# A change to a kernel

A Trainium2 kernel in raw Bass. Each change is traced through the code before it is run; then its result is given, and at the end why.

## The inputs

From the reference program:

~~~python
kernel_name = 'mk_cond_resid_d4_seqx_r4_c012d0'
~~~

The reference program's inputs, by name, type and shape:

~~~text
x: float32 [64, 64, 512]
itok_B_0_15: int32 [64]
itok_B_0_6: int32 [64]
itok_Bx257_0_4111: int32 [64, 257]
itok_B_37_3939: int32 [64]
itok_B_0_7: int32 [64]
fside_8xS_0: float32 [8, 64]
L0_cond_W: float32 [16, 512, 512]
L0_cond_b: float32 [16, 512]
L1_cond_W: float32 [512, 512]
L1_cond_A: float32 [8, 16, 512]
L1_cond_Bm: float32 [8, 512, 16]
L1_cond_scalings: float32 [8]
L2_cond_Wq: float32 [512, 512]
L2_cond_Wk: float32 [256, 512]
L2_cond_Wv: float32 [256, 512]
L2_cond_Wo: float32 [512, 512]
L2_cond_q_norm_scale: float32 [64]
L2_cond_k_norm_scale: float32 [64]
L2_cond_k_blocks: float32 [4112, 4, 16, 64]
L2_cond_v_blocks: float32 [4112, 4, 16, 64]
L3_cond_weights: float32 [8, 64, 64]
~~~

## The kernel

This version passes the check below. Parts that the changes do not touch are left out, as marked.

~~~python
import concourse.bass as bass
from concourse import mybir
from contextlib import ExitStack
F32 = mybir.dt.float32
F32R = mybir.dt.float32r
I32 = mybir.dt.int32
ALU = mybir.AluOpType
ACT = mybir.ActivationFunctionType
AX = mybir.AxisListType
NB, T, D = 64, 64, 512
P = 128
DC = D // P
NP = NB // 2
NE, NA, RANK, NS = 16, 8, 16, 8
H, G, HD = 8, 4, 64
GP = G // 2
BLK, NSLOT, NBLK = 16, 257, 4112
WIN = 256
NK = WIN + T
KVD = 2 * G * HD
WSLOT = (WIN + T) // BLK + 1
WHALF = (WSLOT + 1) // 2
NWIN = 254
RUNS = T // BLK + 1
NRUN = NB * RUNS
REAL_COLS = (0, 12, 12 + RUNS * BLK, 12 + RUNS * BLK + NRUN, 13 + RUNS * BLK + NRUN)
REALS = REAL_COLS[4] + 2 * HD
PREP_STEP = NP - 22
MERGE_PARTS = 4
ROW_STEP = NP - 5
EPS = 1e-6
NONE = 60000
BIG = float(2.0 ** 100)
NEGLEN = WIN + WSLOT * BLK
BITS = 9
PAIR = 2
ROWLEN = NK + 2 ** BITS
KV_SLOTS = 8
KV_AHEAD = 2
KV_EARLY = 4
PACE = 3
PV_INCS = 1
WARM, WARM_X, WARM_T, WARM_Q, WARM_KEYS = 9, 6, 6, 24, 26
OWN = P
XT0 = 4 * DC * D
ROT0 = XT0 + 2 * DC * P
TAB0 = ROT0 + 3 * 12 * HD
CS0 = TAB0 + 2 * 2 * 4 * 32
def build(nc, a):
    ctx = ExitStack()
    with ctx:
        def sb(name, shape, dt=F32, scope=ctx):
            return scope.enter_context(nc.sbuf_tensor(name, shape, dt))
        def sem(name):
            return ctx.enter_context(nc.semaphore(name))
        old_pairs = a["kvrows"].rearrange("(q r) n -> q (r n)", r=PAIR)
        new_rows = nc.dram_tensor("new_rows", (NB * T, KVD), F32).ap()
        x2_dram = nc.dram_tensor("x2_dram", (NP, P, D), F32).ap()
        q_dram = nc.dram_tensor("q_dram", (NB, P, GP * P), F32).ap()
        writer = nc.dram_tensor("writer", (NBLK, BLK), I32).ap()
        tok_dram = nc.dram_tensor("tok_dram", (NB, RUNS * BLK), F32).ap()
        blk_dram = nc.dram_tensor("blk_dram", (NB, RUNS), F32).ap()
# ... lines 63 to 85 left out
        same = sb("same", [P, 3, NRUN])
# ... lines 87 to 123 left out
        with ExitStack() as first:
# ... lines 125 to 129 left out
            x1t_hi, x1t_lo, x2t_hi, x2t_lo = (sb(n, [P, DC, P], F32R, first) for n in ("x1t_hi", "x1t_lo", "x2t_hi", "x2t_lo"))
        q_in = sb("q_in", [P, 4, GP, P])
        wo_hi, wo_lo = (sb(n, [P, DC, D], F32R) for n in ("wo_hi", "wo_lo"))
        kt = sb("kt", [P, 2, GP, T + NK])
        big = sb("big", [P, 2 * 2 * G * NK])
        sm = big[:, 0:2 * G * NK].rearrange("p (s g n) -> p s g n", s=2, g=G)
        prob = big[:, 2 * G * NK:].rearrange("p (s n) -> p s n", s=2)
        mask = sb("mask", [P, 2, T + NK])
        neg_max = sb("neg_max", [P, 2, G])
        row_sum = sb("row_sum", [P, 2, G])
        recip = sb("recip", [P, 2, G])
        pt = sb("pt", [P, 2, 2, 2, P])
        pt2 = sb("pt2", [P, 2, P])
        ot_hi, ot_lo = (sb(n, [P, 2, DC, P], F32R) for n in ("ot_hi", "ot_lo"))
        x2_in, x3, x4 = x_in, bias_in, x1
        bd = sb("bd", [P, 2, P])
        sbias = sb("sbias", [P, 2, 1])
        ps = [ctx.enter_context(nc.psum_tensor(f"ps{i}", [P, 512], F32)) for i in range(8)]
        ps_l0, ps_t2, ps_t3, ps_t1, ps_q, ps_kv, ps_la, ps_l1 = ps
        ps_s, ps_kt, ps_pt, ps_pt2, ps_o, ps_x = ps[0:2], ps[2], ps[3:5], ps[5], ps[6], ps[7]
        ps_last, ps_mix = ps[0:2], ps[2:4]
        ld_ids, ld_small, ld_ident, ld_la, ld_w1, ld_lb, ld_wq, ld_wkv, ld_late, ld_wo = (sem(n) for n in (
            "ld_ids", "ld_small", "ld_ident", "ld_la", "ld_w1", "ld_lb", "ld_wq", "ld_wkv", "ld_late", "ld_wo"))
        cols_i, win_idx_ready, win_loaded = sem("cols_i"), sem("win_idx_ready"), sem("win_loaded")
        dv = sem("dv")
        pool_set, gains_ready = sem("pool_set"), sem("gains_ready")
        runs_stored, runs_loaded, none_stored = sem("runs_stored"), sem("runs_loaded"), sem("none_stored")
        merged_ready, writer_stored, table_loaded = sem("merged_ready"), sem("writer_stored"), sem("table_loaded")
        rows_ready, idx_t, idx_ready = sem("rows_ready"), sem("idx_t"), sem("idx_ready")
        ld_in = [sem(f"ld_in{i}") for i in range(2)]
        ld_xt = [sem(f"ld_xt{i}") for i in range(2)]
        ld_w0 = [sem(f"ld_w0{i}") for i in range(4)]
        ld_first, ld_rope = sem("ld_first"), sem("ld_rope")
        l0_done, t1_done, la_done, h_done = sem("l0_done"), sem("t1_done"), sem("la_done"), sem("h_done")
        t2_done, qkv_done, t3_done = sem("t2_done"), sem("qkv_done"), sem("t3_done")
        x1_ready, xam_ready, x2_ready = sem("x1_ready"), sem("xam_ready"), sem("x2_ready")
        ss_ready, ab_ready = sem("ss_ready"), sem("ab_ready")
        wo_hi_ready, wo_lo_ready, othi_ready = sem("wo_hi_ready"), sem("wo_lo_ready"), sem("othi_ready")
        w_hi_ready, w1_lo_ready, wqkv_lo_ready = sem("w_hi_ready"), sem("w1_lo_ready"), sem("wqkv_lo_ready")
        x1hi_ready, x1lo_ready, x2hi_ready, x2lo_ready = (sem(n) for n in ("x1hi_ready", "x1lo_ready", "x2hi_ready", "x2lo_ready"))
        x1t_ready, qt_ready, sqv_ready = sem("x1t_ready"), sem("qt_ready"), sem("sqv_ready")
        xb_ready, tab_ready, rms_a, rms_ready = sem("xb_ready"), sem("tab_ready"), sem("rms_a"), sem("rms_ready")
        rot_sum, rot_ready = sem("rot_sum"), sem("rot_ready")
        kv_done, sqk_ready, v_ready, k_last, q_last = (sem(n) for n in ("kv_done", "sqk_ready", "v_ready", "k_last", "q_last"))
        st_x2 = [sem(f"st_x2{i}") for i in range(2)]
        st_kv = [sem(f"st_kv{i}") for i in range(2)]
        st_q = [sem(f"st_q{i}") for i in range(2)]
        ld_q = [sem(f"ld_q{i}") for i in range(4)]
        ld_pair = [sem(f"ld_pair{i}") for i in range(2)]
        g_old = [sem(f"g_old{i}") for i in range(KV_SLOTS)]
        g_new = [sem(f"g_new{i}") for i in range(KV_SLOTS)]
        s_done, kt_done, pt_done, pv_done = sem("s_done"), sem("kt_done"), sem("pt_done"), sem("pv_done")
        wo_done, l3_done = sem("wo_done"), sem("l3_done")
        ld_mask = sem("ld_mask")
        mask_ready, sm_ready, recip_ready = sem("mask_ready"), sem("sm_ready"), sem("recip_ready")
        pt0_ready, pt1_ready, pt2_ready, ot_ready = sem("pt0_ready"), sem("pt1_ready"), sem("pt2_ready"), sem("ot_ready")
        x3_ready, x4_ready = sem("x3_ready"), sem("x4_ready")
        e_ready, kt_ready, prob_ready = sem("e_ready"), sem("kt_ready"), sem("prob_ready")
        st_out = [sem(f"st_out{i}") for i in range(2)]
        SMALL_DMAS = 2
        IN_DMAS = 5
        TOK_PARTS = 4
        PAIR_DMAS = 5
        def loop(eng, step, slots, first, end, last):
            for n in range(first):
                step(n, n // slots, n % slots)
            with eng.Fori(first // slots, last // slots) as j:
                for s in range(slots):
                    step(j * slots + s, j, s)
            for n in range(last, end):
                step(n, n // slots, n % slots)
        COLUMN_PARTS, WHOLE = ((0, D // 2), (D // 2, D)), ((0, D),)
        def is_last(pair):
            return isinstance(pair, int) and pair == NP - 1
        def on(n, lag, count):
            return not isinstance(n, int) or 0 <= n - lag < count
        def wait(eng, semaphore, value):
            if not isinstance(value, int) or value > 0:
                eng.wait_ge(semaphore, value)
        waits_passed = {"pool": sem("pool_waits_passed"), "dve": sem("dve_waits_passed")}
        def wait_alone(eng, name, semaphore, value):
            wait(eng, semaphore, value)
            if not isinstance(value, int):
                eng.sem_inc(waits_passed[name], 1)
        block = ctx.enter_context(nc.Block())
        @block.sync
        def _(sp):
# ... lines 217 to 304 left out
            for s in range(2):
                sp.dma_start(mask[:, s, 0:T], a["own"]).then_inc(ld_mask, 16)
                sp.dma_start(mask[:, s, NK:], a["own"]).then_inc(ld_mask, 16)
            def load_queries(b, s):
                wait(sp, s_done, b * G - 3 * G if not isinstance(b, int) or b >= 4 else 0)
                if isinstance(b, int) and b == NB - 2:
                    sp.wait_ge(st_q[1], NP // 2 * 16)
                sp.dma_start(q_in[:, s, :, :].rearrange("p g m -> p (g m)"),
                             q_dram[bass.ds(b, 1)].rearrange("o p n -> (o p) n")).then_inc(ld_q[s], 16)
            for b in range(2):
                load_queries(b, b)
            def phase_two(b, j, s):
                if on(b, -2, NB):
                    load_queries(b + 2, (s + 2) % 4)
                if s % 2 == 0 and on(b, 6, NB):
                    k, t = (b // 2 if isinstance(b, int) else j * 2 + s // 2) - 3, 1 - s // 2
                    for i, (n0, n1) in enumerate(COLUMN_PARTS if is_last(k) else WHOLE):
                        sp.wait_ge(x4_ready, k + 1 + i)
                        sp.dma_start(a["out"][bass.ds(k, 1), :, n0:n1].rearrange("o p d -> (o p) d"), x4[:, t, n0:n1]).then_inc(st_out[t], 16)
                if s % 2 == 0 and on(b, 2, NB):
                    k, t = (b // 2 if isinstance(b, int) else j * 2 + s // 2) - 1, 1 - s // 2
# ... lines 326 to 334 left out
            for t in range(2):
                sp.wait_ge(st_out[t], (NP // 2 + (len(COLUMN_PARTS) - 1 if t == (NP - 1) % 2 else 0)) * 16)
                sp.wait_ge(st_kv[t], NP // 2 * 16)
            sp.wait_ge(writer_stored, 48)
            sp.wait_ge(none_stored, 16)
        @block.gpsimd
        def _(pool):
# ... lines 342 to 347 left out
            def store_writers():
                pool.wait_ge(none_stored, 16)
                pool.wait_ge(merged_ready, 1)
                for m in range(3):
                    n = P if m < 2 else NB
                    pool.indirect_dma_start(out=writer, out_offset=bass.IndirectOffsetOnAxis(ap=wr_idx[0:n, m:m + 1], axis=0),
                                            in_=merged_i[0:n, m, :], in_offset=None,
                                            bounds_check=NBLK - 1, oob_is_err=False).then_inc(writer_stored, 16)
            def load_writers(w0, w1):
                pool.wait_ge(writer_stored, 48)
                pool.wait_ge(cols_i, 1)
                for w in range(w0, min(w1, WHALF)):
                    pool.indirect_dma_start(out=table_i[:, w, :], out_offset=None, in_=writer,
                                            in_offset=bass.IndirectOffsetOnAxis(ap=win_both[:, w:w + 1], axis=0)).then_inc(
                                                table_loaded, 16)
            def sum_x_bias(k, j, s):
                pool.wait_ge(ld_in[s], IN_DMAS * 16 * (j + 1) - (2 * 16 if isinstance(s, int) and s == 0 else 0))
                nc.gpsimd.tensor_tensor(xb[:, s, :], x_in[:, s, :], bias_in[:, s, :], ALU.add).then_inc(xb_ready, 1)
            SIDE = {PREP_STEP + 3 * MERGE_PARTS: store_writers}
# ... lines 367 to 398 left out
            def gather_old(b):
                s = b % KV_SLOTS
                if b >= KV_SLOTS:
                    pool.wait_ge(pv_done, PV_INCS * (b - KV_SLOTS + 1))
                if s == ROT0 // (3 * KVD) and b < KV_SLOTS:
                    pool.wait_ge(q_last, 1)
                n = b - KV_AHEAD - PACE + 1
                if n >= 0:
                    pool.wait_ge(s_done, G * n + 2)
                pool.indirect_dma_start(out=kv[:, s, 0:PAIR, :].rearrange("p c n -> p (c n)"), out_offset=None, in_=old_pairs,
                                        in_offset=bass.IndirectOffsetOnAxis(ap=idx[:, b, 0:1], axis=0)).then_inc(g_old[s], 16)
            def gather_first():
                pool.wait_ge(idx_ready, 1)
                pool.wait_ge(l0_done, NP)
                for b in range(KV_EARLY):
                    gather_old(b)
            SIDE[NP - 1] = gather_first
            loop(pool, phase_one, 2, 4, NP + 1, PREP_STEP)
            def last_pow(g0, g1, count):
                t = (NP - 1) % 2
                pool.wait_ge(ss_ready, count)
                nc.gpsimd.tensor_tensor(rms[:, t, g0:g1], ss[:, t, g0:g1], neg_half[:, g0:g1], ALU.pow).then_inc(rms_ready, 1)
# ... lines 421 to 427 left out
            def gather_new(b):
                s = b % KV_SLOTS
                n = b - PACE
                if n == 0:
                    pool.wait_ge(s_done, G)
                if n > 0:
                    pool.wait_ge(pt_done, 3 * n)
                pool.indirect_dma_start(out=kv[0:OWN, s, 2, :], out_offset=None, in_=new_rows,
                                        in_offset=bass.IndirectOffsetOnAxis(ap=idx[0:OWN, b, 3:4], axis=0)).then_inc(g_new[s], 16)
                pool.wait_ge(g_old[s], 16 * (b // KV_SLOTS + 1))
                for c in range(2):
                    if n >= 0 and c == 0:
                        pool.wait_ge(kt_done, 2 * n + 4)
                    if n == -1 and c == 1:
                        pool.wait_ge(s_done, 1)
                    if n >= 0 and c == 1:
                        pool.wait_ge(prob_ready, G * n + 2)
# ... lines 445 to 455 left out
        def _(pe):
            def keep_warm(count):
                for _ in range(count):
                    nc.tensor.transpose(ps_l0[:, 0:P], ident[:, :], ident[:, :])
            def warm_up(count):
                for _ in range(count):
                    nc.tensor.matmul(ps_l1[:, 0:P], none_i[:, 0:P].bitcast(F32), none_i[:, P:2 * P].bitcast(F32), start=True, stop=True)
            def experts(k, j, s):
# ... lines 464 to 472 left out
                for c in range(DC):
# ... lines 474 to 476 left out
                    for h in range(2):
                        last = nc.tensor.matmul(ps_l0[T * h:T * h + T, :], xt[:, s, c, T * h:T * h + T],
                                                w0[:, 2 * s + h, c * D:(c + 1) * D], start=(c == 0), stop=(c == DC - 1))
                last.then_inc(l0_done, 1)
                if isinstance(k, int) and k == 0:
                    warm_up(WARM_X)
            def transpose_x2(k, r):
                pe.wait_ge(x2_ready, k)
                wait(pe, x2lo_ready, k - 1)
                for c in range(DC):
                    last = nc.tensor.transpose(ps_t2[:, c * P:(c + 1) * P], x2[:, r, c * P:(c + 1) * P], ident[:, :])
                last.then_inc(t2_done, 1)
            def project_inputs(k):
                if isinstance(k, int) and k == NP:
# ... lines 491 to 493 left out
                    for ps_out, n0, done in ((ps_kv, D, kv_done), (ps_q, 0, qkv_done)):
                        for x_part, w_part in ((x2t_hi, wqkv_hi), (x2t_hi, wqkv_lo), (x2t_lo, wqkv_hi)):
                            if x_part is x2t_lo:
                                pe.wait_ge(x2lo_ready, k)
                            for c in range(DC):
                                last = nc.tensor.matmul(ps_out[:, :], x_part[:, c, :], w_part[:, c, n0:n0 + D],
                                                        start=(c == 0 and x_part is x2t_hi and w_part is wqkv_hi),
                                                        stop=(c == DC - 1 and x_part is x2t_lo))
                        last.then_inc(done, 1)
                elif on(k, 1, NP):
                    pe.wait_ge(x2hi_ready, k)
# ... lines 505 to 516 left out
                    for ps_out, n0 in ((ps_q, 0), (ps_kv, D)):
# ... lines 518 to 521 left out
                        for c in range(DC):
                            last = nc.tensor.matmul(ps_out[:, :], x2t_hi[:, c, :], wqkv_lo[:, c, n0:n0 + D], start=False, stop=(c == DC - 1))
                    last.then_inc(qkv_done, 1)
            def transpose_queries(k, s):
                if isinstance(k, int) and k == NP + 1:
                    pe.wait_ge(q_last, 1)
                else:
                    pe.wait_ge(rot_ready, k - 1)
                wait(pe, qt_ready, k - 2)
                for c in range(DC):
                    last = nc.tensor.transpose(ps_t3[:, c * P:(c + 1) * P], q_rot[:, s, c * P:(c + 1) * P], ident[:, :])
                last.then_inc(t3_done, 1)
            def phase_one(k, j, s):
                r = 1 - s
# ... lines 536 to 544 left out
                if isinstance(k, int) and k == NP - 1:
                    pe.wait_ge(rows_ready, 1)
                    pe.wait_ge(xam_ready, NP - 1)
                    for c in range(2):
                        nc.tensor.transpose(ps_la[:, (1 + c) * P:(2 + c) * P], rows[0][:, c:WIN:PAIR], ident[:, :])
                    nc.tensor.transpose(ps_la[:, P + WIN:], rows[0][:, WIN:WIN + P], ident[:, :]).then_inc(idx_t, 1)
                if on(k, 2, NP) and not (isinstance(k, int) and k == NP):
                    transpose_queries(k, s)
                if on(k, 0, NP):
# ... lines 554 to 557 left out
                    for c in range(DC):
                        last = nc.tensor.transpose(ps_t1[:, c * P:(c + 1) * P], x1[:, s, c * P:(c + 1) * P], ident[:, :])
                    last.then_inc(t1_done, 1)
                    if isinstance(k, int) and k == 0:
                        warm_up(WARM_T)
# ... lines 563 to 568 left out
                if on(k, 0, NP):
# ... lines 570 to 575 left out
                    for c in range(DC):
                        last = nc.tensor.matmul(ps_la[:, 0:P], lora_a[:, c, :], x1t[:, c, :], start=(c == 0), stop=(c == DC - 1))
                    last.then_inc(la_done, 1)
                    wait(pe, x2_ready, k)
                    if isinstance(k, int) and k == 0:
# ... lines 581 to 584 left out
                    for x_part, w_part in ((x1t_hi, w1_hi), (x1t_hi, w1_lo), (x1t_lo, w1_hi)):
                        for c in range(DC):
                            nc.tensor.matmul(ps_l1[:, :], x_part[:, c, :], w_part[:, c, :],
                                             start=(c == 0 and x_part is x1t_hi and w_part is w1_hi), stop=False)
                    pe.wait_ge(xam_ready, k + 1)
                    if isinstance(k, int) and k == 0:
                        pe.wait_ge(ld_lb, 16)
                    nc.tensor.matmul(ps_l1[:, :], xam[:, s, :], lora_b[:, :], start=False, stop=True).then_inc(h_done, 1)
            loop(pe, phase_one, 2, 4, NP + 2, NP - 2)
            pe.wait_ge(idx_ready, 1)
# ... lines 595 to 597 left out
            pe.wait_ge(qt_ready, NP)
            own_kt = ps_kt[:, 0:T + NK].rearrange("p (n t) -> p n t", t=T)[:, 0::5, :]
            def transpose_keys(b, j, s, p):
                if p == 0:
                    pe.wait_ge(g_old[s], 16 * (j + 1))
                    pe.wait_ge(g_new[s], 48 * (j + 1))
                wait(pe, kt_ready, 2 * b + p)
                for c in range(2):
                    nc.tensor.transpose(ps_kt[:, T + c * P:T + (c + 1) * P], kv[:, s, c, p * P:(p + 1) * P], ident[:, :])
                last = nc.tensor.transpose(own_kt, kv[:, s, 2, p * P:(p + 1) * P], ident[:, :])
                last.then_inc(kt_done, 1)
            keep_warm(WARM_KEYS)
            for p in range(GP):
                transpose_keys(0, 0, 0, p)
            def phase_two(b, j, s):
                r = (s - 1) % KV_SLOTS
                first_half, second_half = s % 2 == 1 and on(b, 3, NB), s % 2 == 0 and on(b, 4, NB)
                pair = (b // 2 if isinstance(b, int) else j * (KV_SLOTS // 2) + s // 2) - (1 if s % 2 else 2)
                pair_s = (s // 2 + s % 2) % 2
                def scores(g):
                    wait(pe, sm_ready, G * b + g - 1)
                    if g % 2 == 0:
                        pe.wait_ge(kt_ready, 2 * b + g // 2 + 1)
                    if g == 0:
                        pe.wait_ge(ld_q[s % 4], 16 * (j * 2 + s // 4 + 1))
                    r0, k0 = HD * (g % 2), T * (1 - g % 2)
                    nc.tensor.matmul(ps_s[g % 2][:, 0:NK], q_in[r0:r0 + HD, s % 4, g // 2, :], kt[r0:r0 + HD, s % 2, g // 2, k0:k0 + NK],
                                     start=True, stop=True).then_inc(s_done, 1)
                def transpose_probs():
                    for p, copied in ((0, pt0_ready), (1, pt1_ready)):
                        pe.wait_ge(prob_ready, G * b - G + 2 * p + 2)
                        wait(pe, copied, b - 1)
                        for q in range(2):
                            for c in range(2):
                                last = nc.tensor.transpose(ps_pt[p][:, (q * 2 + c) * P:(q * 2 + c + 1) * P],
                                                           prob[:, r % 2, (5 * p + 3 * q + c) * P:(5 * p + 3 * q + c + 1) * P], ident[:, :])
                        last.then_inc(pt_done, 1)
                    wait(pe, pt2_ready, b - 1)
                    for p in range(GP):
                        last = nc.tensor.transpose(ps_pt2[:, p * P:(p + 1) * P], prob[:, r % 2, (5 * p + 2) * P:(5 * p + 3) * P], ident[:, :])
                    last.then_inc(pt_done, 1)
                def values():
                    pe.wait_ge(pt0_ready, b)
                    pe.wait_ge(pt1_ready, b)
                    pe.wait_ge(pt2_ready, b)
                    wait(pe, ot_ready, b - 1)
                    for p in range(GP):
                        for c in range(2):
                            for q in range(2):
                                v0 = G * HD + (2 * p + q) * HD
                                nc.tensor.matmul(ps_o[HD * q:HD * q + HD, p * P:(p + 1) * P], kv[:, r, c, v0:v0 + HD], pt[:, p, q, c, :],
                                                 start=(c == 0 and p == 0), stop=False, skip_group_check=True)
                    for p in range(GP):
                        for q in range(2):
                            v0 = G * HD + (2 * p + q) * HD
                            last = nc.tensor.matmul(ps_o[HD * q:HD * q + HD, p * P:(p + 1) * P], kv[T * q:T * q + T, r, 2, v0:v0 + HD],
                                                    pt2[T * q:T * q + T, p, :], start=False, stop=(p == GP - 1), skip_group_check=True)
                    last.then_inc(pv_done, 1)
                def project(chunks, out, n0=0, n1=D):
                    for c in chunks:
                        for n, (o_part, w_part) in enumerate(((ot_hi, wo_hi), (ot_hi, wo_lo), (ot_lo, wo_hi))):
                            last = nc.tensor.matmul(out[:, n0:n1], o_part[:, pair_s, c, :], w_part[:, c, n0:n1],
                                                    start=(c == 0 and n == 0), stop=(c == DC - 1 and n == 2))
                    return last
                if on(b, 0, NB):
                    scores(0)
                    scores(1)
                if on(b, -1, NB):
                    transpose_keys(b + 1, j + (s == KV_SLOTS - 1), (s + 1) % KV_SLOTS, 0)
                behind_probs = isinstance(b, int) and b == NB
                if second_half and not behind_probs and not is_last(pair):
                    project(range(DC // 2, DC), ps_x).then_inc(wo_done, 1)
                if on(b, 1, NB):
                    transpose_probs()
                if second_half and behind_probs:
                    project(range(DC // 2, DC), ps_x).then_inc(wo_done, 1)
                if on(b, 0, NB):
                    scores(2)
                    scores(3)
                if first_half:
                    pe.wait_ge(ot_ready, 2 * pair + 2)
                    if isinstance(b, int) and b == 3:
                        pe.wait_ge(wo_hi_ready, 1)
                        pe.wait_ge(wo_lo_ready, DC)
                    if is_last(pair):
                        for i, (n0, n1) in enumerate(COLUMN_PARTS):
                            project(range(DC), ps_last[i], n0, n1).then_inc(wo_done, 1)
                    else:
                        wait(pe, x4_ready, pair)
                        project(range(DC // 2), ps_x)
                if on(b, -1, NB):
                    transpose_keys(b + 1, j + (s == KV_SLOTS - 1), (s + 1) % KV_SLOTS, 1)
                if behind_probs:
                    values()
                if second_half:
                    pe.wait_ge(ld_pair[pair_s], PAIR_DMAS * 16 * (j * 2 + s // 4))
                    for i, (n0, n1) in enumerate(COLUMN_PARTS if is_last(pair) else WHOLE):
                        pe.wait_ge(x3_ready, pair + 1 + i)
                        nc.tensor.matmul((ps_mix[i] if is_last(pair) else ps_x)[:, n0:n1], bd[:, pair_s, :], x3[:, pair_s, n0:n1],
                                         start=True, stop=True).then_inc(l3_done, 1)
                if on(b, 1, NB) and not behind_probs:
                    values()
            loop(pe, phase_two, KV_SLOTS, KV_SLOTS, NB + 3, NB - KV_SLOTS)
        @block.scalar
        def _(act):
            act.dma_start(numbers[:, :], a["numbers"]).then_inc(ld_small, 16)
            act.dma_start(reals[:, :], a["reals"]).then_inc(ld_small, 16)
            act.wait_ge(ld_w1, 16)
            nc.scalar.activation(w1_hi[:, :, :], w1_stage, ACT.Copy).then_inc(w_hi_ready, 1)
            def copy_queries(k, j, s):
                act.wait_ge(t3_done, k - 1)
                wait(act, st_q[s], 16 * j - 16)
                nc.scalar.activation(q_t[:, s, :, :, :], ps_t3[:, :].rearrange("p (c h t) -> p h c t", c=DC, h=2),
                                     ACT.Copy).then_inc(qt_ready, 1)
            def store_queries(k, s):
                act.wait_ge(qt_ready, k - 1)
                act.dma_start(q_dram[bass.ds(k * 2 - 4, 2)].rearrange("h p n -> p h n"),
                              q_t[:, s, :, :, :].rearrange("p h c t -> p h (c t)")).then_inc(st_q[s], 16)
            def phase_one(k, j, s):
                r = 1 - s
                if on(k, 1, NP):
                    act.wait_ge(t2_done, k)
                    wait(act, qkv_done, k - 1)
                    nc.scalar.activation(x2t_hi[:, :, :].rearrange("p c t -> p (c t)"), ps_t2[:, :], ACT.Copy).then_inc(x2hi_ready, 1)
                if on(k, 2, NP) and not (isinstance(k, int) and k == NP):
                    copy_queries(k, j, s)
                if on(k, 0, NP):
# ... lines 725 to 758 left out
            phase_one(NP + 1, (NP + 1) // 2, (NP + 1) % 2)
            def copy_keys(b, s, p):
                act.wait_ge(kt_done, 2 * b + p + 1)
                wait(act, s_done, G * b - G if not isinstance(b, int) or b >= 2 else 0)
                nc.scalar.activation(kt[:, s % 2, p, :], ps_kt[:, 0:T + NK], ACT.Copy).then_inc(kt_ready, 1)
            for p in range(GP):
                copy_keys(0, 0, p)
            def phase_two(b, j, s):
                def exps(g):
                    act.wait_ge(sm_ready, G * b + g + 1)
                    wait(act, pt_done, 3 * b - 3)
                    nc.scalar.activation(prob[:, s % 2, g * NK:(g + 1) * NK], sm[:, s % 2, g, :], ACT.Exp, bias=neg_max[:, s % 2, g:g + 1],
                                         scale=-1.0, accum_out=row_sum[:, s % 2, g:g + 1]).then_inc(e_ready, 1)
                def copy_second():
                    act.wait_ge(pt_done, 3 * b - 1)
                    wait(act, pv_done, b - 1)
                    nc.scalar.activation(pt[:, 1, :, :, :].rearrange("p q c t -> p (q c t)"), ps_pt[1][:, :], ACT.Copy).then_inc(pt1_ready, 1)
                def copy_own():
                    act.wait_ge(pt_done, 3 * b)
                    nc.scalar.activation(pt2[:, :, :].rearrange("p q t -> p (q t)"), ps_pt2[:, 0:GP * P], ACT.Copy).then_inc(pt2_ready, 1)
                if on(b, 0, NB):
                    exps(0)
                    exps(1)
                if on(b, -1, NB):
                    copy_keys(b + 1, s + 1, 0)
                if on(b, 1, NB):
                    copy_second()
                    copy_own()
                if on(b, 0, NB):
                    exps(2)
                    exps(3)
                if on(b, -1, NB):
                    copy_keys(b + 1, s + 1, 1)
                if on(b, 1, NB):
                    pair = (b - 1) // 2 if isinstance(b, int) else j * 2 + (s - 1) // 2
                    h = (s - 1) % 2
                    act.wait_ge(pv_done, b)
                    wait(act, wo_done, pair - 1)
                    nc.scalar.activation(ot_hi[:, ((s - 1) % 4) // 2, :, T * h:T * h + T],
                                         ps_o[:, 0:2 * P].rearrange("p (c t) -> p c t", c=2 * GP), ACT.Copy).then_inc(othi_ready, 1)
            loop(act, phase_two, 4, 4, NB + 1, NB - 4)
        @block.vector
        def _(dve):
            chain = [0]
            def link(ins):
                chain[0] += 1
                ins.then_inc(dv, 1)
                dve.wait_ge(dv, chain[0])
            V = nc.vector
# ... lines 808 to 841 left out
            def take_tables():
                dve.wait_ge(win_loaded, 32)
                link(V.tensor_copy(win_f[:, :, :], win_i[:, :, :]))
                link(V.tensor_copy(win_both[NB:P, :], win_i[NB:P, 0, 0:WHALF]))
                link(V.tensor_copy(win_both[0:NB, 0:WSLOT - WHALF], win_i[0:NB, 0, WHALF:]))
                link(V.tensor_copy(win_both[0:NB, WSLOT - WHALF:], win_i[0:NB, 0, WSLOT - 1:]))
                V.tensor_copy(scol[:, 5:6], scol[:, 3:4]).then_inc(cols_i, 1)
                for m in range(3):
                    for h in range(2 if m < 2 else 1):
                        link(V.tensor_copy(run_col[T * h:T * h + T, m:m + 1], win_f[T * h:T * h + T, 1, 2 * m + h:2 * m + h + 1]))
            def merge_runs(m, part):
                n = P if m < 2 else NB
                if part == 0:
                    dve.wait_ge(runs_loaded, (1 + TOK_PARTS) * 16)
                    count_later(m, n)
                for o in range(BLK * part // MERGE_PARTS, BLK * (part + 1) // MERGE_PARTS):
                    link(V.tensor_tensor_reduce(later[0:n, :], same[0:n, m, :], tok_row[0:n, :, o], 1.0, 0.0, ALU.mult, ALU.max,
                                                accum_out=merged[0:n, m, o:o + 1]))
                if part == MERGE_PARTS - 1:
                    name_writers(m, n)
            def count_later(m, n):
                link(V.tensor_scalar(same[0:n, m, :], blk_row[0:n, :], run_col[0:n, m:m + 1], None, ALU.is_equal))
                link(V.scalar_tensor_tensor(later[0:n, :], run_row[0:n, :], fcols[0:n, R0 + m:R0 + m + 1], same[0:n, m, :],
                                            ALU.is_gt, ALU.mult, accum_out=cnt[0:n, m:m + 1]))
            def name_writers(m, n):
                link(V.scalar_tensor_tensor(wr_idx[0:n, m:m + 1], cnt[0:n, m:m + 1], 8192.0, run_col[0:n, m:m + 1], ALU.mult, ALU.add))
                link(V.tensor_scalar(merged2[0:n, m, :], merged[0:n, m, :], 0.0, NONE + 1.0, ALU.is_equal, ALU.mult))
                link(V.scalar_tensor_tensor(merged_i[0:n, m, :], merged[0:n, m, :], -1.0, merged2[0:n, m, :], ALU.add, ALU.add))
                if m == 2:
                    V.tensor_copy(scol[:, 6:7], scol[:, 3:4]).then_inc(merged_ready, 1)
            def make_rows():
                link(V.memset(rows[0][:, NEGLEN:], 0.0))
                link(V.tensor_scalar(win_f[:, 0, :], win_f[:, 0, :], float(BLK), None, ALU.mult))
                link(V.tensor_tensor(rows[0][0:NB, WIN:NEGLEN].rearrange("p (w o) -> p w o", o=BLK),
                                     win_f[0:NB, 0, :].unsqueeze(2).to_broadcast([NB, WSLOT, BLK]),
                                     mrow[0:NB, 0:BLK].unsqueeze(1).to_broadcast([NB, WSLOT, BLK]), ALU.add))
                dve.wait_ge(table_loaded, 16 * WHALF)
                link(V.tensor_copy(rows[0][NB:P, WIN:WIN + WHALF * BLK], table_i[NB:P, :, :].rearrange("p w o -> p (w o)")))
                link(V.tensor_copy(rows[0][NB:P, WIN + WHALF * BLK:NEGLEN],
                                   table_i[0:NB, 0:WSLOT - WHALF, :].rearrange("p w o -> p (w o)")))
                link(V.tensor_copy(rows[0][:, 0:WIN], rows[0][:, WIN:WIN + 1].to_broadcast([P, WIN])))
            def shift_rows(part):
                for i in range(3 * part, min(3 * part + 3, BITS - 1)):
                    n = BITS - 1 - i
                    size = NK + 2 ** n - 1
                    src, dst = rows[i % 2], rows[(i + 1) % 2]
                    link(V.tensor_tensor(shifted[:, 0:size], src[:, 2 ** n:2 ** n + size], src[:, 0:size], ALU.subtract))
                    link(V.scalar_tensor_tensor(dst[:, 0:size], shifted[:, 0:size], bits[:, n:n + 1], src[:, 0:size], ALU.mult, ALU.add))
                if part == 2:
                    link(V.tensor_tensor(shifted[:, 0:T], rows[0][:, WIN - 1:NK - 1], rows[0][:, WIN:NK], ALU.subtract))
                    link(V.scalar_tensor_tensor(rows[0][:, NK:NK + T], shifted[:, 0:T], bits[:, 0:1], rows[0][:, WIN:NK], ALU.mult, ALU.add))
                    V.tensor_copy(rows[0][:, WIN:NK], rows[0][:, NK:NK + T]).then_inc(rows_ready, 1)
            def take_indices():
                dve.wait_ge(idx_t, 1)
                tview = ps_la[:, P:].rearrange("p (c w b) -> p c w b", c=3, w=2)
                V.tensor_scalar(idx[:, :, 0], tview[:, 0, 0, :], 1.0 / PAIR, None, ALU.mult)
                for c in range(PAIR):
                    V.tensor_copy(idx[:, :, 1 + c], tview[:, c, 1, :])
                V.tensor_copy(idx[:, :, 3], tview[:, 2, 1, :]).then_inc(idx_ready, 1)
            def rotate_last(k, r):
# ... lines 902 to 906 left out
                for w, src, g0, n in ((1, ps_kv, 8, 4), (0, ps_q, 0, 8)):
                    g1 = g0 + n
                    dve.wait_ge(sqk_ready if w else sqv_ready, 1 if w else k)
                    link(V.tensor_reduce(ss[:, r, g0:g1], sq[:, g0:g1, :], AX.X, ALU.add))
                    V.tensor_scalar(ss[:, r, g0:g1], ss[:, r, g0:g1], 1.0 / HD, EPS, ALU.mult, ALU.add).then_inc(ss_ready, 1)
# ... lines 912 to 919 left out
                    link(V.tensor_tensor(rot[:, g0:g1, :], rot_a[:, g0:g1, :], rot_b[:, g0:g1, :], ALU.add))
                    dve.wait_ge(rms_ready, k if w else k + 1)
                    out = kv_out[:, r, 0:256] if w else q_rot[:, r, :]
                    V.tensor_tensor(out.rearrange("p (g d) -> p g d", d=HD), rot[:, g0:g1, :],
                                    rms[:, r, g0:g1].unsqueeze(2).to_broadcast([P, n, HD]), ALU.mult).then_inc(k_last if w else q_last, 1)
                V.tensor_copy(scol[:, 7:8], scol[:, 3:4]).then_inc(ab_ready, 1)
            SIDE = {2: take_tables, ROW_STEP: make_rows, NP - 1: take_indices}
# ... lines 927 to 931 left out
            def add_x1(k, s):
                dve.wait_ge(l0_done, k + 1)
                dve.wait_ge(xb_ready, k + 1)
                wait(dve, t1_done, k - 1)
                wait(dve, x2_ready, k - 1)
                V.tensor_tensor(x1[:, s, :], ps_l0[:, :], xb[:, s, :], ALU.add).then_inc(x1_ready, 1)
            def split_x2(k):
                dve.wait_ge(x2hi_ready, k)
                V.tensor_tensor(x2t_lo[:, :, :].rearrange("p c t -> p (c t)"), ps_t2[:, :],
                                x2t_hi[:, :, :].rearrange("p c t -> p (c t)").bitcast(F32), ALU.subtract).then_inc(x2lo_ready, 1)
            def split_inputs(i):
                dve.wait_ge(w_hi_ready, 2 + i)
                V.tensor_tensor(wqkv_lo[:, :, D * i:D * i + D], wqkv_stage[:, :, D * i:D * i + D],
                                wqkv_hi[:, :, D * i:D * i + D].bitcast(F32), ALU.subtract).then_inc(wqkv_lo_ready, 1)
            def phase_one(k, j, s):
# ... lines 947 to 971 left out
                elif on(k, 1, NP):
# ... lines 973 to 979 left out
                    for w, src, g0, n in ((0, ps_q, 0, 8), (1, ps_kv, 8, 4)):
# ... lines 981 to 984 left out
                        V.tensor_tensor(rot_b[:, g0:g0 + n, 0:32], u[:, :, 32:64], t[:, 2, :].unsqueeze(1).to_broadcast([P, n, 32]), ALU.mult)
                        last = V.tensor_tensor(rot_b[:, g0:g0 + n, 32:64], u[:, :, 0:32], t[:, 3, :].unsqueeze(1).to_broadcast([P, n, 32]),
                                               ALU.mult)
                    last.then_inc(ab_ready, 1)
                if on(k, 0, NP):
                    dve.wait_ge(h_done, k + 1)
# ... lines 991 to 994 left out
            def make_mask(b, s):
                wait(dve, sm_ready, G * b - G)
                V.tensor_copy(mask[:, s % 2, NK - 1:NK], beyond[:, bass.ds(b, 1)])
                V.tensor_scalar(mask[:, s % 2, T:NK - 1], iota[:, 0:WIN - 1], first_key[:, bass.ds(b, 1)], BIG,
                                ALU.is_lt, ALU.mult).then_inc(mask_ready, 1)
            dve.wait_ge(ld_late, 16)
            dve.wait_ge(ld_mask, 4 * 16)
            make_mask(0, 0)
            def phase_two(b, j, s):
                def copy_first():
                    dve.wait_ge(pt_done, 3 * b - 2)
                    wait(dve, pv_done, b - 1)
                    V.tensor_copy(pt[:, 0, :, :, :].rearrange("p q c t -> p (q c t)"), ps_pt[0][:, :]).then_inc(pt0_ready, 1)
                def split_outputs():
                    dve.wait_ge(othi_ready, b)
                    h, t = (s - 1) % 2, ((s - 1) % 4) // 2
                    V.tensor_tensor(ot_lo[:, t, :, T * h:T * h + T], ps_o[:, 0:2 * P].rearrange("p (c t) -> p c t", c=2 * GP),
                                    ot_hi[:, t, :, T * h:T * h + T].bitcast(F32), ALU.subtract).then_inc(ot_ready, 1)
                added, finished = s % 2 == 0 and on(b, 4, NB), s % 2 == 1 and on(b, 5, NB)
                pair, pair_s = (b // 2 if isinstance(b, int) else j * 2 + s // 2) - 2, s // 2
                def masked(g):
                    dve.wait_ge(s_done, G * b + g + 1)
                    wait_alone(dve, "dve", e_ready, G * b + g - 2 * G + 1)
                    k0 = T * (1 - g % 2)
                    V.tensor_tensor_reduce(sm[:, s % 2, g, :], ps_s[g % 2][:, 0:NK], mask[:, s % 2, k0:k0 + NK], 1.0, 3.0e38,
                                           ALU.add, ALU.min, accum_out=neg_max[:, s % 2, g:g + 1]).then_inc(sm_ready, 1)
                if on(b, 0, NB):
                    dve.wait_ge(mask_ready, b + 1)
                    masked(0)
                    masked(1)
                if finished:
                    wait(dve, st_out[pair_s], 16 * (j - 1))
                    for i, (n0, n1) in enumerate(COLUMN_PARTS if is_last(pair) else WHOLE):
                        dve.wait_ge(l3_done, pair + 1 + i)
                        dve.wait_ge(x3_ready, pair + 1 + i)
                        V.scalar_tensor_tensor(x4[:, pair_s, n0:n1], (ps_mix[i] if is_last(pair) else ps_x)[:, n0:n1], sbias[:, pair_s, 0:1],
                                               x3[:, pair_s, n0:n1], ALU.add, ALU.add).then_inc(x4_ready, 1)
                if on(b, 1, NB):
                    copy_first()
                if added:
                    dve.wait_ge(ld_pair[pair_s], PAIR_DMAS * 16 * j)
                    for i, (n0, n1) in enumerate(COLUMN_PARTS if is_last(pair) else WHOLE):
                        dve.wait_ge(wo_done, pair + 1 + i)
                        V.tensor_tensor(x3[:, pair_s, n0:n1], (ps_last[i] if is_last(pair) else ps_x)[:, n0:n1], x2_in[:, pair_s, n0:n1],
                                        ALU.add).then_inc(x3_ready, 1)
                if on(b, 0, NB):
                    masked(2)
                    masked(3)
                if on(b, 0, NB):
                    dve.wait_ge(e_ready, G * b + G)
                    wait(dve, prob_ready, G * b - G)
                    V.reciprocal(recip[:, s % 2, :], row_sum[:, s % 2, :]).then_inc(recip_ready, 1)
                    dve.wait_ge(recip_ready, b + 1)
                    for g in range(G):
                        V.tensor_scalar(prob[:, s % 2, g * NK:(g + 1) * NK], prob[:, s % 2, g * NK:(g + 1) * NK], recip[:, s % 2, g:g + 1], None,
                                        ALU.mult).then_inc(prob_ready, 1)
                if on(b, -1, NB):
                    make_mask(b + 1, s + 1)
                if isinstance(b, int) and b < 2:
                    dve.wait_ge(wo_hi_ready, 1)
                    for c in range(2 * b, 2 * b + 2):
                        V.tensor_tensor(wo_lo[:, c, :], wo_stage[:, c, :], wo_hi[:, c, :].bitcast(F32), ALU.subtract).then_inc(wo_lo_ready, 1)
# ... lines 1057 to 1059 left out
def kernel(x, itok_B_0_15, itok_B_0_6, itok_Bx257_0_4111, itok_B_37_3939, itok_B_0_7, fside_8xS_0, L0_cond_W, L0_cond_b,
# ... lines 1061 to 1065 left out
    A = np.ascontiguousarray
# ... lines 1067 to 1071 left out
    windows = np.lib.stride_tricks.sliding_window_view(padded, WSLOT, axis=1)
    wq = np.asarray(L2_cond_Wq).reshape(GP, 2, 2, HD, DC, P).transpose(5, 4, 0, 2, 1, 3)
    wo = np.asarray(L2_cond_Wo).reshape(D, GP, 2, 2, HD).transpose(2, 4, 1, 3, 0)
    kvrows = np.concatenate([np.asarray(t).transpose(0, 2, 1, 3).reshape(NBLK * BLK, G * HD)
                             for t in (L2_cond_k_blocks, L2_cond_v_blocks)], axis=1)
# ... lines 1077 to 1094 left out
    row = np.arange(P)
# ... lines 1096 to 1107 left out
    arrays.update({
# ... lines 1109 to 1115 left out
        "numbers": A(np.concatenate([np.tile(kvl, 2)[:, None], np.broadcast_to(kvl, (P, NB)),
# ... lines 1117 to 1123 left out
    aps = {n: nc.dram_tensor("in_" + n, v.shape, mybir.dt.from_np(v.dtype), kind="ExternalInput").ap() for n, v in arrays.items()}
    aps["out"] = nc.dram_tensor("out", (NP, P, D), F32, kind="ExternalOutput").ap()
# ... lines 1126 to 1129 left out
~~~

## The check

Each version is built for the chip and then run in the instruction-level simulator with its race detector on. The run must end, and the outputs must be finite and agree with the reference within bounds. A version can fail by a data race, a semaphore race, a deadlock, NaN or inf, wrong values, a read of memory that it has not written, or a refusal by the build. The simulator fills memory that was never written with NaN and refuses most reads of bytes that still belong to an earlier tile. The race detector takes semaphore waits and drains, with what follows from them, as order. Queue order serves between TensorE's matmuls and transposes, except in the row-tile case below; on another engine it does not order a compute instruction's write after an earlier compute instruction's read, whatever the distance. It also counts as data races, when nothing orders them, two engines on one PSUM bank and 32-partition quadrant, reads included; two matmuls from different row tiles of one tiling mode into one bank and quadrant; and two Pool instructions in which different Q7 cores both read or both write the same 16 partitions, the cores being counted from each operand's start partition. A wait on an engine's compute instruction covers its earlier compute instructions. Most reads of SBUF or PSUM bytes last written under another tensor's name are refused, padding included.

## Change 1, to the kernel above

~~~diff
--- before.py
+++ after.py
@@ -42,6 +42,8 @@
 PV_INCS = 1
 WARM, WARM_X, WARM_T, WARM_Q, WARM_KEYS = 9, 6, 6, 24, 26
 OWN = P
+BANK = 512
+S0 = (0, 3 * BANK - NK, NK, 3 * BANK - 2 * NK)
 XT0 = 4 * DC * D
 ROT0 = XT0 + 2 * DC * P
 TAB0 = ROT0 + 3 * 12 * HD
@@ -144,9 +146,12 @@
         x2_in, x3, x4 = x_in, bias_in, x1
         bd = sb("bd", [P, 2, P])
         sbias = sb("sbias", [P, 2, 1])
-        ps = [ctx.enter_context(nc.psum_tensor(f"ps{i}", [P, 512], F32)) for i in range(8)]
+        banks = ctx.enter_context(nc.psum_tensor("banks", [P, 8 * BANK], F32))
+        ps = [banks[:, BANK * i:BANK * (i + 1)] for i in range(8)]
         ps_l0, ps_t2, ps_t3, ps_t1, ps_q, ps_kv, ps_la, ps_l1 = ps
-        ps_s, ps_kt, ps_pt, ps_pt2, ps_o, ps_x = ps[0:2], ps[2], ps[3:5], ps[5], ps[6], ps[7]
+        ps_s = [banks[:, n:n + NK] for n in S0]
+        ps_kt, ps_pt, ps_pt2, ps_x = ps[3], ps[4:6], ps[6][:, 0:GP * P], ps[7]
+        ps_o = ps[6][:, GP * P:2 * GP * P]
         ps_last, ps_mix = ps[0:2], ps[2:4]
         ld_ids, ld_small, ld_ident, ld_la, ld_w1, ld_lb, ld_wq, ld_wkv, ld_late, ld_wo = (sem(n) for n in (
             "ld_ids", "ld_small", "ld_ident", "ld_la", "ld_w1", "ld_lb", "ld_wq", "ld_wkv", "ld_late", "ld_wo"))
@@ -178,7 +183,7 @@
         ld_pair = [sem(f"ld_pair{i}") for i in range(2)]
         g_old = [sem(f"g_old{i}") for i in range(KV_SLOTS)]
         g_new = [sem(f"g_new{i}") for i in range(KV_SLOTS)]
-        s_done, kt_done, pt_done, pv_done = sem("s_done"), sem("kt_done"), sem("pt_done"), sem("pv_done")
+        s_shared, s_done, kt_done, pt_done, pv_done = sem("s_shared"), sem("s_done"), sem("kt_done"), sem("pt_done"), sem("pv_done")
         wo_done, l3_done = sem("wo_done"), sem("l3_done")
         ld_mask = sem("ld_mask")
         mask_ready, sm_ready, recip_ready = sem("mask_ready"), sem("sm_ready"), sem("recip_ready")
@@ -614,15 +619,21 @@
                 first_half, second_half = s % 2 == 1 and on(b, 3, NB), s % 2 == 0 and on(b, 4, NB)
                 pair = (b // 2 if isinstance(b, int) else j * (KV_SLOTS // 2) + s // 2) - (1 if s % 2 else 2)
                 pair_s = (s // 2 + s % 2) % 2
-                def scores(g):
-                    wait(pe, sm_ready, G * b + g - 1)
-                    if g % 2 == 0:
-                        pe.wait_ge(kt_ready, 2 * b + g // 2 + 1)
-                    if g == 0:
-                        pe.wait_ge(ld_q[s % 4], 16 * (j * 2 + s // 4 + 1))
-                    r0, k0 = HD * (g % 2), T * (1 - g % 2)
-                    nc.tensor.matmul(ps_s[g % 2][:, 0:NK], q_in[r0:r0 + HD, s % 4, g // 2, :], kt[r0:r0 + HD, s % 2, g // 2, k0:k0 + NK],
-                                     start=True, stop=True).then_inc(s_done, 1)
+                def scores():
+                    pe.wait_ge(ld_q[s % 4], 16 * (j * 2 + s // 4 + 1))
+                    wait(pe, sm_ready, G * b)
+                    pe.wait_ge(kt_ready, 2 * b + 2)
+                    def piece(g, n0, n1):
+                        r0, k0 = HD * (g % 2), T * (1 - g % 2)
+                        return nc.tensor.matmul(banks[:, S0[g] + n0:S0[g] + n1], q_in[r0:r0 + HD, s % 4, g // 2, :],
+                                                kt[r0:r0 + HD, s % 2, g // 2, k0 + n0:k0 + n1], start=True, stop=True)
+                    piece(2, BANK - NK, NK).then_inc(s_shared, 1)
+                    piece(1, 0, NK).then_inc(s_done, 1)
+                    piece(0, 0, NK).then_inc(s_done, 1)
+                    piece(3, P, NK)
+                    piece(2, 0, BANK - NK).then_inc(s_done, 1)
+                    pe.wait_ge(s_shared, b + 1)
+                    piece(3, 0, P).then_inc(s_done, 1)
                 def transpose_probs():
                     for p, copied in ((0, pt0_ready), (1, pt1_ready)):
                         pe.wait_ge(prob_ready, G * b - G + 2 * p + 2)
@@ -633,6 +644,7 @@
                                                            prob[:, r % 2, (5 * p + 3 * q + c) * P:(5 * p + 3 * q + c + 1) * P], ident[:, :])
                         last.then_inc(pt_done, 1)
                     wait(pe, pt2_ready, b - 1)
+                    wait(pe, ot_ready, b - 1)
                     for p in range(GP):
                         last = nc.tensor.transpose(ps_pt2[:, p * P:(p + 1) * P], prob[:, r % 2, (5 * p + 2) * P:(5 * p + 3) * P], ident[:, :])
                     last.then_inc(pt_done, 1)
@@ -660,20 +672,18 @@
                                                     start=(c == 0 and n == 0), stop=(c == DC - 1 and n == 2))
                     return last
                 if on(b, 0, NB):
-                    scores(0)
-                    scores(1)
-                if on(b, -1, NB):
-                    transpose_keys(b + 1, j + (s == KV_SLOTS - 1), (s + 1) % KV_SLOTS, 0)
+                    scores()
                 behind_probs = isinstance(b, int) and b == NB
                 if second_half and not behind_probs and not is_last(pair):
                     project(range(DC // 2, DC), ps_x).then_inc(wo_done, 1)
+                if on(b, -1, NB):
+                    transpose_keys(b + 1, j + (s == KV_SLOTS - 1), (s + 1) % KV_SLOTS, 0)
                 if on(b, 1, NB):
                     transpose_probs()
                 if second_half and behind_probs:
                     project(range(DC // 2, DC), ps_x).then_inc(wo_done, 1)
-                if on(b, 0, NB):
-                    scores(2)
-                    scores(3)
+                if on(b, -1, NB):
+                    transpose_keys(b + 1, j + (s == KV_SLOTS - 1), (s + 1) % KV_SLOTS, 1)
                 if first_half:
                     pe.wait_ge(ot_ready, 2 * pair + 2)
                     if isinstance(b, int) and b == 3:
@@ -685,8 +695,6 @@
                     else:
                         wait(pe, x4_ready, pair)
                         project(range(DC // 2), ps_x)
-                if on(b, -1, NB):
-                    transpose_keys(b + 1, j + (s == KV_SLOTS - 1), (s + 1) % KV_SLOTS, 1)
                 if behind_probs:
                     values()
                 if second_half:
@@ -776,10 +784,13 @@
                 def copy_own():
                     act.wait_ge(pt_done, 3 * b)
                     nc.scalar.activation(pt2[:, :, :].rearrange("p q t -> p (q t)"), ps_pt2[:, 0:GP * P], ACT.Copy).then_inc(pt2_ready, 1)
+                keys_lead = s % 2 == 1
+                if keys_lead and on(b, -1, NB):
+                    copy_keys(b + 1, s + 1, 0)
                 if on(b, 0, NB):
                     exps(0)
                     exps(1)
-                if on(b, -1, NB):
+                if not keys_lead and on(b, -1, NB):
                     copy_keys(b + 1, s + 1, 0)
                 if on(b, 1, NB):
                     copy_second()
@@ -1013,15 +1024,11 @@
                 added, finished = s % 2 == 0 and on(b, 4, NB), s % 2 == 1 and on(b, 5, NB)
                 pair, pair_s = (b // 2 if isinstance(b, int) else j * 2 + s // 2) - 2, s // 2
                 def masked(g):
-                    dve.wait_ge(s_done, G * b + g + 1)
+                    dve.wait_ge(s_done, G * b + G)
                     wait_alone(dve, "dve", e_ready, G * b + g - 2 * G + 1)
                     k0 = T * (1 - g % 2)
-                    V.tensor_tensor_reduce(sm[:, s % 2, g, :], ps_s[g % 2][:, 0:NK], mask[:, s % 2, k0:k0 + NK], 1.0, 3.0e38,
+                    V.tensor_tensor_reduce(sm[:, s % 2, g, :], ps_s[g], mask[:, s % 2, k0:k0 + NK], 1.0, 3.0e38,
                                            ALU.add, ALU.min, accum_out=neg_max[:, s % 2, g:g + 1]).then_inc(sm_ready, 1)
-                if on(b, 0, NB):
-                    dve.wait_ge(mask_ready, b + 1)
-                    masked(0)
-                    masked(1)
                 if finished:
                     wait(dve, st_out[pair_s], 16 * (j - 1))
                     for i, (n0, n1) in enumerate(COLUMN_PARTS if is_last(pair) else WHOLE):
@@ -1029,7 +1036,13 @@
                         dve.wait_ge(x3_ready, pair + 1 + i)
                         V.scalar_tensor_tensor(x4[:, pair_s, n0:n1], (ps_mix[i] if is_last(pair) else ps_x)[:, n0:n1], sbias[:, pair_s, 0:1],
                                                x3[:, pair_s, n0:n1], ALU.add, ALU.add).then_inc(x4_ready, 1)
-                if on(b, 1, NB):
+                if on(b, 0, NB):
+                    dve.wait_ge(mask_ready, b + 1)
+                    masked(0)
+                    masked(1)
+                if s % 2 == 0 and on(b, 0, NB):
+                    masked(2)
+                if s % 2 == 1 and on(b, 1, NB):
                     copy_first()
                 if added:
                     dve.wait_ge(ld_pair[pair_s], PAIR_DMAS * 16 * j)
@@ -1037,8 +1050,11 @@
                         dve.wait_ge(wo_done, pair + 1 + i)
                         V.tensor_tensor(x3[:, pair_s, n0:n1], (ps_last[i] if is_last(pair) else ps_x)[:, n0:n1], x2_in[:, pair_s, n0:n1],
                                         ALU.add).then_inc(x3_ready, 1)
+                if s % 2 == 0 and on(b, 1, NB):
+                    copy_first()
+                if s % 2 == 1 and on(b, 0, NB):
+                    masked(2)
                 if on(b, 0, NB):
-                    masked(2)
                     masked(3)
                 if on(b, 0, NB):
                     dve.wait_ge(e_ready, G * b + G)
~~~

### Trace

1. The hunks, in order.
- `BANK = 512`, and `S0` = (0, 1216, 320, 896) with NK = 320.
- One PSUM tensor `banks` replaces eight. `ps_s[g]` = columns S0[g]..S0[g]+320; `ps_kt` bank 3, `ps_pt` banks 4 and 5, `ps_pt2` bank 6 columns 0..256, `ps_o` bank 6 columns 256..512, `ps_x` bank 7; `ps_last` banks 0, 1; `ps_mix` banks 2, 3.
- New semaphore `s_shared`.
- `scores()` issues six matmuls for all four groups, behind `sm_ready >= 4b` and `kt_ready >= 2b+2`.
- `wait(pe, ot_ready, b - 1)` before the `ps_pt2` transposes.
- TensorE order: scores, project, keys half 0, `transpose_probs`, keys half 1, first-half project.
- ScalarE: `copy_keys(b+1, .., 0)` leads the exps for odd s.
- VectorE: `masked` waits for `s_done >= 4b+4`; `masked`, `copy_first`, `finished` and `added` are reordered.

2. Score layout. g0 is 0..320 (bank 0). g2 is 320..640 (banks 0, 1). g3 is 896..1216 (banks 1, 2). g1 is 1216..1536 (bank 2). The ranges are disjoint. The pieces:
- A `piece(2,192,320)`: 512..640, bank 1, rows 0..64.
- B `piece(1,0,320)`: bank 2, rows 64..128.
- C `piece(0,0,320)`: bank 0, rows 0..64.
- D `piece(3,128,320)`: 1024..1216, bank 2, rows 64..128.
- E `piece(2,0,192)`: 320..512, bank 0, rows 0..64.
- F `piece(3,0,128)`: 896..1024, bank 1, rows 64..128.

Each output lies within one bank. Does a second `start=True` in a bank spoil the first result? The Trainium skill, "PSUM — Partial Sum Buffer", states that it clears written-bits and leaves data, and no score piece accumulates. All 320 columns of every group are written before `masked` reads them.

3. Two row tiles in one bank? Within a trip only bank 1 has both, A and F, and `pe.wait_ge(s_shared, b + 1)` stands between them. Across trips, A of b+1 follows F of b behind `sm_ready >= 4(b+1)`, which follows `s_done >= 4b+4`, F's increment. `s_shared` rises once per trip, and A of b+1 comes after the wait in TensorE's stream, so only one increment can meet it.

4. `s_done` still rises 4 per trip (B, C, E, F), and matmuls complete in program order. The waits at multiples of G in `load_queries`, `copy_keys` and `masked` mean all pieces finished. Pool's `G * n + 2` and `1` waits are pacing (`PACE`), while slot reuse in `gather_old` rests on `pv_done`. The rest of `gather_new` is left out. All increments come from one engine in order.

5. Score banks against VectorE. `masked(0..3)` of trip b start after F. The next writes wait for `sm_ready >= 4b+4`, the last of those reads. The operand `ps_s[2]` spans two banks; whether the builder accepts that is not printed, though multi-bank reads are a trn2 feature.

6. Bank 6, now shared. Writers: `ps_pt2` transposes and `values()`. Readers: `copy_own` and the `ot_hi` copy on ScalarE, `split_outputs` on VectorE.
- Transposes of trip b wait for `ot_ready >= b-1`, the split of trip b-1, which waited for `othi_ready >= b-1`. Both readers of `ps_o` are done.
- `values()` of trip b waits for `pt2_ready >= b`, so `copy_own(b)` is done.
- `copy_own(b)` waits for `pt_done >= 3b`, which follows the split of b-1 through the new wait.
- `split_outputs` of trip b waits for `othi_ready >= b`; ScalarE's copy before it waited for `pv_done >= b`, which follows `copy_own(b)`.
- The transposes come before the `start=(c == 0 and p == 0)` matmuls and none falls inside the group. Each q clears its own two quadrants, so the p=1 columns 384..512 overwrite.
- The `values()` matmuls on `kv[T*q:...]` use two row tiles, but write partitions 0..64 and 64..128, different quadrants. The 128-row transposes are separated from them by the chains above.

The call site of `split_outputs` is among the lines left out.

7. Bank 3, `ps_kt`. `transpose_keys(b+1, p)` waits for `kt_ready >= 2(b+1)+p`. For p=0 that is `copy_keys(b,1)`, for p=1 it is `copy_keys(b+1,0)`: the previous reader each time. Before the loop, bank 3 is phase one's `ps_t1`, and bank 6 is `ps_la`, whose reads by `take_indices` are covered by `pe.wait_ge(idx_ready, 1)`. Readers of `ps_t1` precede the `ps_l1` matmuls of pair 31 by data dependence, in lines left out. `keep_warm` writes bank 0 with full-row transposes before C of trip 0, on the same queue, and is not a second row tile of the 64-row mode.

8. The tail. `ps_last` (banks 0, 1) is written at b=65, pair 31, behind `ot_ready >= 64`, the split of trip 64, which VectorE issues after `masked(3)` of trip 63; a wait on it covers the earlier reads. `ps_mix` (banks 2, 3) at b=66 waits for `x3_ready >= 32`, later still. The last `ps_kt` read, `copy_keys(63,1)`, precedes `scores` of 63 through `kt_ready >= 128`. Nothing overlaps there.

9. A cycle of waits? Even trip, b=4:
- Scores need `sm_ready >= 16` (VectorE trip 3) and `kt_ready >= 10` (ScalarE trip 3).
- VectorE runs `masked(0..2)`, which need `e_ready` from trip 2 only. `added` needs `wo_done >= 1` from the project right after scores.
- Keys(5,0) need `kt_ready >= 10`, already met. `g_new` for batch 5 has n=2: `pt_done >= 6`, `kt_done >= 8`, `prob_ready >= 10`, all from trips up to 2.
- `transpose_probs` needs `prob_ready >= 16` and `ot_ready >= 3`, from trip 3. `copy_first` then gets `pt_done >= 10`.
- Keys(5,1) need `kt_ready >= 11`: ScalarE's `exps(0)`, `exps(1)`, `copy_keys(5,0)`, fed by `masked(0..1)` and `kt_done >= 11`.
- `values()` needs `copy_second` and `copy_own`, which follow directly, and `copy_first`.

Odd trip, b=5: `finished` leads and needs `l3_done >= 1` from TensorE trip 4 and `st_out[0]` at 0. ScalarE's leading `copy_keys(6,0)` needs keys(6,0), issued straight after scores, and `s_done >= 20`. The first-half project needs `x4_ready >= 1` from `finished`. The printed waits all resolve, and trips 0 and 64 drop terms through `on`.

10. `copy_keys` moved early: it writes `kt[:, (s+1)%2, 0, :]`, last read by scores of b-1, covered by `s_done >= 4b`. `make_mask` keeps `sm_ready >= 4(b+1)-4`. `sm` reuse keeps its `e_ready` wait. The removed per-group waits on `sm_ready` and `kt_ready` are replaced by stronger ones.

11. Weighing. No printed access is left unordered, the counts agree with the passing code, and the values are computed from the same operands. The riskiest new accesses are F into bank 1 after A, closed by `pe.wait_ge(s_shared, b + 1)`, and the `ps_pt2` transposes into shared bank 6, closed by `wait(pe, ot_ready, b - 1)`. The remaining risk is a bank conflict at the phase boundary in unprinted lines, then a builder check on grouped or bank-spanning operands. The forecast is a pass.

Verdict before the run: it passes the check (chance of passing: 70 in 100).

### Result

The version passed the check. It also gave the right result on a Trainium2 chip.

## Why change 1 passed

A near version failed with a data race:

~~~text
PsumBankConflict: PSUM bank conflict (core 0): PE WRITE(banks) and the earlier PE WRITE(banks) both use PSUM bank 0, partitions 0-31, and nothing orders them: the earlier instruction is PE instruction #2033 and engine PE is only synchronized with PE instructions through #2029. PSUM collision: two Tensor Engine matmuls from different row tiles (stationary operands at SBUF partitions 0 and 64, tiling mode 64x128) write the same PSUM bank quadrant (partitions 0-127 and 0-127) without ordering. The PE array runs different row tiles of one tiling mode concurrently; on trn2 this is NRT error 1004 (PSUM_COLLISION) at 4 or more fp32 columns per matmul and silently wrong sums at 1-2 columns.
[cut]
~~~

From that version to this one (the hunks that bear on the fault; one other is left out):

~~~diff
--- before.py
+++ after.py
@@ -44,4 +44,5 @@
 OWN = P
 BANK = 512
+S0 = (0, 3 * BANK - NK, NK, 3 * BANK - 2 * NK)
 XT0 = 4 * DC * D
 ROT0 = XT0 + 2 * DC * P
@@ -149,5 +150,5 @@
         ps = [banks[:, BANK * i:BANK * (i + 1)] for i in range(8)]
         ps_l0, ps_t2, ps_t3, ps_t1, ps_q, ps_kv, ps_la, ps_l1 = ps
-        ps_s = banks[:, 0:G * NK].rearrange("p (g n) -> p g n", g=G)
+        ps_s = [banks[:, n:n + NK] for n in S0]
         ps_kt, ps_pt, ps_pt2, ps_x = ps[3], ps[4:6], ps[6][:, 0:GP * P], ps[7]
         ps_o = ps[6][:, GP * P:2 * GP * P]
@@ -183,5 +184,5 @@
         g_old = [sem(f"g_old{i}") for i in range(KV_SLOTS)]
         g_new = [sem(f"g_new{i}") for i in range(KV_SLOTS)]
-        s_done, kt_done, pt_done, pv_done = sem("s_done"), sem("kt_done"), sem("pt_done"), sem("pv_done")
+        s_shared, s_done, kt_done, pt_done, pv_done = sem("s_shared"), sem("s_done"), sem("kt_done"), sem("pt_done"), sem("pv_done")
         wo_done, l3_done = sem("wo_done"), sem("l3_done")
         ld_mask = sem("ld_mask")
@@ -622,13 +623,16 @@
                     pe.wait_ge(ld_q[s % 4], 16 * (j * 2 + s // 4 + 1))
                     wait(pe, sm_ready, G * b)
-                    for g in range(G):
-                        if g % 2 == 0:
-                            pe.wait_ge(kt_ready, 2 * b + g // 2 + 1)
+                    pe.wait_ge(kt_ready, 2 * b + 2)
+                    def piece(g, n0, n1):
                         r0, k0 = HD * (g % 2), T * (1 - g % 2)
-                        cuts = [g * NK] + [n for n in range(BANK, G * NK, BANK) if g * NK < n < (g + 1) * NK] + [(g + 1) * NK]
-                        for n0, n1 in zip(cuts, cuts[1:]):
-                            last = nc.tensor.matmul(banks[:, n0:n1], q_in[r0:r0 + HD, s % 4, g // 2, :],
-                                                    kt[r0:r0 + HD, s % 2, g // 2, k0 + n0 - g * NK:k0 + n1 - g * NK], start=True, stop=True)
-                        last.then_inc(s_done, 1)
+                        return nc.tensor.matmul(banks[:, S0[g] + n0:S0[g] + n1], q_in[r0:r0 + HD, s % 4, g // 2, :],
+                                                kt[r0:r0 + HD, s % 2, g // 2, k0 + n0:k0 + n1], start=True, stop=True)
+                    piece(2, BANK - NK, NK).then_inc(s_shared, 1)
+                    piece(1, 0, NK).then_inc(s_done, 1)
+                    piece(0, 0, NK).then_inc(s_done, 1)
+                    piece(3, P, NK)
+                    piece(2, 0, BANK - NK).then_inc(s_done, 1)
+                    pe.wait_ge(s_shared, b + 1)
+                    piece(3, 0, P).then_inc(s_done, 1)
                 def transpose_probs():
                     for p, copied in ((0, pt0_ready), (1, pt1_ready)):
~~~

The weakest place is the packing of four 320-column score groups into banks 0 to 2, since even groups use the row tile at partition 0 (`r0, k0 = HD * (g % 2), ...`) and odd groups the one at 64. The deciding rule comes from the message and agrees with the Trainium skill, "PSUM — Partial Sum Buffer": two row tiles of one tiling mode may not write one bank and quadrant without order, and queue order does not give it.

`S0 = (0, 3 * BANK - NK, NK, 3 * BANK - 2 * NK)` leaves bank 0 to groups 0 and 2 and bank 2 to groups 3 and 1. Only bank 1 is mixed, at 512..640 and 896..1024, and `pe.wait_ge(s_shared, b + 1)` orders those two writes.

The near version cut at `g * NK`: group 0 wrote 0..320, group 1 wrote 320..512, both in bank 0, with no wait for `g == 1`. That is likely the pair #2033 belongs to. In the earlier passing kernel `ps_s[g % 2]` gave each row tile its own bank.

For VectorE, the wait for `s_done` at `G * b + G` covers all pieces. The chip run gave the right result.

The trace in hindsight. Steps 2 and 3 decided it: the six column ranges recount correctly, and `s_shared` closes bank 1. Step 5 supplies the cross-trip order.

One sentence of step 10 is false: the removed waits on `sm_ready` are not all replaced by stronger ones. Groups 2 and 3 waited for 4b+1 and 4b+2, and `wait(pe, sm_ready, G * b)` asks for less. It suffices because each group now has columns of its own, which `masked` of trip b reads only after all of the trip's pieces, so only the reads of trip b-1 must be over.

Among the steps that rested on left-out lines: step 4 (rest of `gather_new`), step 6 (call site of `split_outputs`), step 7 (readers of `ps_t1`), step 9 (`g_new`). Step 7's remark on `keep_warm` rested on reading the rule as limited to one tiling mode, which the message supports. The run settles both doubts of step 11: no conflict at the phase boundary was reported, and the build accepted the bank-spanning `ps_s[2]` and `ps_s[3]`.

To carry over. When matmul outputs are repacked across PSUM banks, list for each bank the start partitions of the stationary operands that write it. Where two row tiles of one tiling mode share a bank and quadrant, find a semaphore wait or a drain, or what follows from them, that puts the first matmul's completion before the second.
